# A change to a kernel

A Trainium2 kernel in raw Bass for eight cores. Each change is traced through the code before it is run; then its result is given, and at the end why.

## The inputs

From the reference program:

~~~python
kernel_name = 'mk_seq_postln_d1_jaxref_1024_0453b4'
def setup_inputs(seed: int = 0):
    np.random.seed(seed)
    _w = jnp.asarray
    def _L0_attn_setup():
        import jax, jax.numpy as jnp
        import numpy as np
        D_MODEL = 1024
        N_HEADS = 16
        D_LATENT = 256
        HEAD_DIM = D_MODEL // N_HEADS
        def apply_rope(x):
            B, T, H, D = x.shape
            inv_freq = 1.0 / 10000.0 ** (jnp.arange(0, D, 2, dtype=jnp.float32) / D)
            t = jnp.arange(T, dtype=jnp.float32)
            freqs = t[:, None] * inv_freq[None, :]
            sin_f = jnp.sin(freqs)[None, :, None, :]
            cos_f = jnp.cos(freqs)[None, :, None, :]
            x1, x2 = jnp.split(x, 2, axis=-1)
            return jnp.concatenate([x1 * cos_f - x2 * sin_f, x1 * sin_f + x2 * cos_f], axis=-1)
        key = jax.random.key(seed)
        ks = jax.random.split(key, 10)
        B, T = (4, 4096)
        s = lambda fan_in: 1.0 / np.sqrt(fan_in)
        return {'x': jax.random.normal(ks[0], (B, T, D_MODEL), dtype=jnp.float32), 'Wq': jax.random.normal(ks[1], (D_MODEL, D_MODEL), dtype=jnp.float32) * s(D_MODEL), 'bq': jnp.zeros((D_MODEL,), jnp.float32), 'Wdown': jax.random.normal(ks[2], (D_MODEL, D_LATENT), dtype=jnp.float32) * s(D_MODEL), 'bdown': jnp.zeros((D_LATENT,), jnp.float32), 'Wup': jax.random.normal(ks[3], (D_LATENT, 2 * D_MODEL), dtype=jnp.float32) * s(D_LATENT), 'bup': jnp.zeros((2 * D_MODEL,), jnp.float32), 'Wout': jax.random.normal(ks[4], (D_MODEL, D_MODEL), dtype=jnp.float32) * s(D_MODEL), 'bout': jnp.zeros((D_MODEL,), jnp.float32)}
    _L0_attn_in = _L0_attn_setup()
    def _L0_ffn_setup():
        import jax, jax.numpy as jnp
        import numpy as np
        DIM = 1024
        HIDDEN = 3072
        SCALE = 1.0 / 127.0
        def _dequant(w_int, dtype):
            return w_int.astype(dtype) * jnp.asarray(SCALE, dtype)
        key = jax.random.key(seed)
        k_x, k_g, k_u, k_d = jax.random.split(key, 4)
        x = jax.random.normal(k_x, (4, 2048, DIM), dtype=jnp.float32)
        w_gate = jax.random.randint(k_g, (HIDDEN, DIM), -127, 128, dtype=jnp.int32)
        w_up = jax.random.randint(k_u, (HIDDEN, DIM), -127, 128, dtype=jnp.int32)
        w_down = jax.random.randint(k_d, (DIM, HIDDEN), -127, 128, dtype=jnp.int32)
        return {'x': x, 'w_gate': w_gate, 'w_up': w_up, 'w_down': w_down}
    _L0_ffn_in = _L0_ffn_setup()
    _d = {
        "L0_attn_x": _L0_attn_in["x"],
        "L0_attn_Wq": _L0_attn_in["Wq"],
        "L0_attn_bq": _L0_attn_in["bq"],
        "L0_attn_Wdown": _L0_attn_in["Wdown"],
        "L0_attn_bdown": _L0_attn_in["bdown"],
        "L0_attn_Wup": _L0_attn_in["Wup"],
        "L0_attn_bup": _L0_attn_in["bup"],
        "L0_attn_Wout": _L0_attn_in["Wout"],
        "L0_attn_bout": _L0_attn_in["bout"],
        "L0_ffn_w_gate": _L0_ffn_in["w_gate"],
        "L0_ffn_w_up": _L0_ffn_in["w_up"],
        "L0_ffn_w_down": _L0_ffn_in["w_down"],
    }
    _x0 = _d["L0_attn_x"]
    _d["L0_attn_x"] = jax.random.normal(jax.random.fold_in(jax.random.key(seed), 1), (4, 8192, 1024), dtype=_x0.dtype)
    del _x0
    return _d
~~~

## The kernel

This version passes the check below. Parts that the changes do not touch are left out, as marked.

~~~python
import contextlib
import itertools
import numpy as np
import ml_dtypes
import concourse.bass as bass
import concourse.mybir as mybir
from concourse.bass_utils import run_bass_kernel_spmd
F32 = mybir.dt.float32
BF16 = mybir.dt.bfloat16
I32 = mybir.dt.int32
AF = mybir.ActivationFunctionType
ALU = mybir.AluOpType
AX = mybir.AxisListType
NCORES = 8
D = 1024
NH = 16
HD = 64
DL = 256
FF = 3072
TPC = 4096
ST = 512
NST = TPC // ST
NCH = TPC // 128
NB = 4
NM = FF // 128
EPS = 1e-5
SCL_FF = 1.0 / (127.0 * 127.0)
VALUES = [f"V{m}{n}" for m in range(4) for n in range(2)]
FIRST = [f"Q{j}" for j in range(8)] + ["L0", "L1"] + VALUES + [f"K{j}" for j in range(8)]
PART = {
# ... lines 31 to 35 left out
LEAD = 5
NQ = NM // 2
PRODUCTS = [
# ... lines 39 to 46 left out
WSUMS = [("A21", "A22", "add"), ("A11", "A22", "add"), ("A12", "A22", "subtract"), ("A11", "A12", "add"),
         ("A21", "A11", "subtract")]
XSUMS = [("B12", "B22", "subtract"), ("B11", "B22", "add"), ("B21", "B22", "add"), ("B21", "B11", "subtract"),
         ("B11", "B12", "add")]
WORDER = [q for q in range(NQ) if 2 * q > LEAD] + [q for q in range(NQ) if 2 * q <= LEAD]
NREP = NM - 2 * NQ + 2 * sum(2 * q <= LEAD for q in range(NQ))
def on_act(u):
    return {"L": 1, "V": 0, "Q": 2, "K": 2}[u[0]]
def build_units():
    units = [(0, u) for u in FIRST]
    span = {}
    for s in range(1, NST):
        for c in range(4):
            for part in range(2):
                a = len(units)
                units += [(s, u) for u in PART[c, part]]
                span[s - 1, c, part] = (a, len(units))
    act = list(itertools.accumulate(on_act(u) for _, u in units))
    dve = list(itertools.accumulate(u[0] == "V" for _, u in units))
    return units, span, act, dve
def build_nc():
    nc = bass.Bass("TRN2", target_bir_lowering=False)
    xt_d = nc.dram_tensor("xt", [NST, 128, 8 * ST], F32, kind="ExternalInput")
    xr_d = nc.dram_tensor("xr", [TPC, D], F32, kind="ExternalInput")
    wq_d = nc.dram_tensor("wq", [128, 8192], F32, kind="ExternalInput")
    wd_d = nc.dram_tensor("wd", [128, 2048], F32, kind="ExternalInput")
    wupk_d = nc.dram_tensor("wupk", [128, 2048], F32, kind="ExternalInput")
    wupv_d = nc.dram_tensor("wupv", [128, 2048], F32, kind="ExternalInput")
    wout_d = nc.dram_tensor("wout", [128, 8192], F32, kind="ExternalInput")
    wgu_d = nc.dram_tensor("wgu", [NM, 128, 2048], I32, kind="ExternalInput")
    wdn_d = nc.dram_tensor("wdn", [128, NM * 1024], I32, kind="ExternalInput")
    bias_d = nc.dram_tensor("bias", [128, 37], F32, kind="ExternalInput")
    bv_d = nc.dram_tensor("bv", [128, 1024], F32, kind="ExternalInput")
    bo_d = nc.dram_tensor("bo", [128, 1024], F32, kind="ExternalInput")
    odd_d = nc.dram_tensor("odd", [128, 16], I32, kind="ExternalInput")
    y_d = nc.dram_tensor("y", [TPC, D], F32, kind="ExternalOutput")
    v_s = [nc.dram_tensor(f"v_s{i}", [128, 4096], BF16) for i in range(2)]
    x1_s = nc.dram_tensor("x1_s", [TPC, D], BF16)
    wgu_s = nc.dram_tensor("wgu_s", [NM, 128, 2048], BF16)
    wst_s = nc.dram_tensor("wst_s", [NM, 128, 2560], BF16)
    units, span, act_upto, dve_upto = build_units()
    NU = len(units)
# ... lines 89 to 99 left out
    with ctx:
        def sb(name, shape, dt, where=ctx):
            return where.enter_context(nc.sbuf_tensor(name, shape, dt))
        def sem(name):
            return ctx.enter_context(nc.semaphore(name))
# ... lines 105 to 112 left out
        nmr = [sb(f"nmr{i}", [128, 1], F32) for i in range(2)]
        wo_f = sb("wo_f", [128, 8192], F32, stage0)
        wupv_f = sb("wupv_f", [128, 2048], F32, stage0)
        stage0.close()
# ... lines 117 to 119 left out
        x1t0 = sb("x1t0", [128, 8 * 1024], BF16)
        sil = [sb(f"sil{i}", [128, 512], BF16) for i in range(4)]
        th = [sb(f"th{i}", [128, 512], F32) for i in range(2)]
        qh0 = sb("qh0", [128, 4096], BF16, late)
# ... lines 124 to 144 left out
        x1b = [sb(f"x1b{i}", [128, 1024], BF16, late) for i in range(2)]
        bo = sb("bo_sb", [128, 1024], F32, late)
        wq = sb("wq_sb", [128, 8192], BF16, early)
        wd = sb("wd_sb", [128, 2048], BF16, early)
# ... lines 149 to 160 left out
        sums.close()
        gu_part = [[sb(f"gupart{i}{j}", [128, 512], F32, low) for j in range(4)] for i in range(2)]
        pad = sb("pad", [128, 6464 - 6144], BF16, low)
        w7 = w7 + [sb(f"w7{i}", [128, 3584], BF16, low) for i in range(2, 4)]
# ... lines 165 to 168 left out
        sp_ = ctx.enter_context(nc.psum_tensor("sp", [128, 2048], F32))
        pj = [ctx.enter_context(nc.psum_tensor(f"pj{i}", [128, 512], F32)) for i in range(4)]
        c_ld, bv_ld, bo_ld = sem("c_ld"), sem("bv_ld"), sem("bo_ld")
        xt0_ld = [sem(f"xt0_ld{c}") for c in range(4)]
        xt1_ld = [sem(f"xt1_ld{i}") for i in range(2)]
        wd_ld, wk_ld = [sem(f"wd_ld{i}") for i in range(2)], [sem(f"wk_ld{i}") for i in range(2)]
        wq_ld = [sem(f"wq_ld{j}") for j in range(8)]
        wv_ld = [sem(f"wv_ld{i}") for i in range(2)]
        wo_ld = [sem(f"wo_ld{j}") for j in range(8)]
        xt_ld = [sem(f"xt_ld{i}") for i in range(2)]
        xr_ld = [sem(f"xr_ld{i}") for i in range(4)]
        v0_st, v0_ld = sem("v0_st"), sem("v0_ld")
        v_st, v_ld = sem("v_st"), [sem(f"v_ld{i}") for i in range(2)]
        x1_st = [sem(f"x1_st{i}") for i in range(2)]
# ... lines 183 to 196 left out
        dve_res, dve_bn, dve_mv, act_x1 = sem("dve_res"), sem("dve_bn"), sem("dve_mv"), sem("act_x1")
        pool_ve, pool_rs, pool_nm = sem("pool_ve"), sem("pool_rs"), sem("pool_nm")
        pe_gu, act_th, dve_ga, act_sil = sem("pe_gu"), sem("act_th"), sem("dve_ga"), sem("act_sil")
        dve_h, pe_dn, dve_r2, act_y = sem("dve_h"), sem("pe_dn"), sem("dve_r2"), sem("act_y")
        dve_ws, dve_xs, pe_st, act_sn = sem("dve_ws"), sem("dve_xs"), sem("pe_st"), sem("act_sn")
        pool_uw, dve_tt, act_sg = sem("pool_uw"), sem("dve_tt"), sem("act_sg")
        spg = sp_[:, :].rearrange("p (n c t) -> p n c t", n=16, t=2)
        def sync_prog(sp):
            for c in range(4):
                sp.dma_start(xt_f[:, c * 1024:(c + 1) * 1024], xt_d[0, :, c * 1024:(c + 1) * 1024]).then_inc(xt0_ld[c], 16)
            for j in range(8):
                sp.dma_start(wq_f[:, j * 1024:(j + 1) * 1024], wq_d[:, j * 1024:(j + 1) * 1024]).then_inc(wq_ld[j], 16)
            for landed, dst, src in ((wd_ld, wd_f, wd_d), (wv_ld, wupv_f, wupv_d), (wk_ld, wupk_f, wupk_d)):
                for i in range(2):
                    sp.dma_start(dst[:, 1024 * i:1024 * (i + 1)], src[:, 1024 * i:1024 * (i + 1)]).then_inc(landed[i], 16)
                if dst is wd_f:
                    sp.dma_start(bv[:, :], bv_d[:, :]).then_inc(bv_ld, 16)
            for i, dst in enumerate((wd_f, wupk_f)):
                sp.wait_ge(dve_cast, 14 + 4 * i)
                sp.dma_start(dst[:, :], xt_d[1, :, 2048 * i:2048 * (i + 1)]).then_inc(xt1_ld[i], 16)
            for j in range(8):
                sp.dma_start(wo_f[:, j * 1024:(j + 1) * 1024], wout_d[:, j * 1024:(j + 1) * 1024]).then_inc(wo_ld[j], 16)
            sp.dma_start(bo[:, :], bo_d[:, :]).then_inc(bo_ld, 16)
            def rows(j):
                sp.dma_start(xb[j % 4][:, :], xr_d[128 * j:128 * (j + 1), :]).then_inc(xr_ld[j % 4], 16)
            def values_out(s):
                sp.wait_ge(dve_ring, dve_upto[vdone[s]])
                sp.dma_start(v_s[s % 2][:, :], vst[:, :]).then_inc(v_st, 16)
            def values_in(s):
                sp.wait_ge(v_st, 16 * s)
                if s >= 2:
                    sp.wait_ge(pe_av, 8 * (s - 1))
                sp.dma_start(vg[s % 2][:, :].rearrange("p (i e) -> p i e", i=16),
                             bass.AP(v_s[s % 2], 0, [[256, 128], [32768, 16], [1, 256]])).then_inc(v_ld[s % 2], 16)
            def gate_up(n):
                sp.dma_start(wgu[n % 4][:, :], wgu_s[n % NM, :, :]).then_inc(wgu_ld[n % 4], 16)
            def gate_up_next(n):
                if n - 4 < NM:
                    sp.wait_ge(pe_gu, 4 * (n - 3))
                if n >= 4 and (n - 4) // 2 in WORDER[:NQ - NREP // 2] or n - 4 >= NM:
                    sp.wait_ge(dve_ws, 5 * (WORDER.index((n - 4) // 2 % NQ) + 1))
                gate_up(n)
            def seven(j):
                q, up = divmod(j % NM, 2)
                if j >= 4:
                    sp.wait_ge(pe_st, 7 * (j - 3))
                dst = w7[j % 4]
                sp.dma_start(dst[:, 0:2560], wst_s[2 * q + up, :, :]).then_inc(w7_ld[j % 4], 16)
                sp.dma_start(dst[:, 2560:3072], wgu_s[2 * q, :, 1024 * up:1024 * up + 512]).then_inc(w7_ld[j % 4], 16)
                sp.dma_start(dst[:, 3072:3584],
                             wgu_s[2 * q + 1, :, 1024 * up + 512:1024 * up + 1024]).then_inc(w7_ld[j % 4], 16)
            for j in range(4):
                rows(j)
            for k in range(NCH + 3):
                s, c = divmod(k, 4)
                if c == 3 and s + 1 < NST:
                    values_in(s + 1)
                if c == 2 and s + 1 < NST:
                    values_out(s + 1)
                if k >= 3:
                    sp.wait_ge(act_x1, k - 2)
                    sp.dma_start(x1_s[128 * (k - 3):128 * (k - 2), :], x1b[(k - 3) % 2][:, :]).then_inc(
                        x1_st[(k - 3) % 2], 16)
                    if k + 1 < NCH:
                        rows(k + 1)
                if k == NCH - 8:
                    sp.wait_ge(x1_st[0], 16 * 4)
                    sp.wait_ge(x1_st[1], 16 * 4)
                    x1_block(sp, 0)
                if k == NCH - 6:
                    sp.wait_ge(wgu_cv, 16 * NM)
                    for n in range(4):
                        gate_up(n)
                if NCH - 4 <= k <= NCH:
                    n = k - (NCH - 4)
                    if n >= 1:
                        sp.wait_ge(pe_gu, 4 * n)
                        gate_up(n + 3)
            sp.wait_ge(x1_st[0], 16 * (NCH // 2))
            sp.wait_ge(x1_st[1], 16 * (NCH // 2))
            for n in range(3 + LEAD, NM + 4):
                gate_up_next(n)
            for b in range(NB):
# ... lines 280 to 282 left out
                for u in range(8):
# ... lines 284 to 287 left out
                    if n >= 2:
                        y_store(sp, n - 2)
                    if b + 1 < NB and u == 0:
                        if b == 0:
                            for i in range(NM + 4, NM + NREP):
                                gate_up_next(i)
                        else:
                            for j in range(NM * b, NM * b + 4):
                                seven(j)
                    if b + 1 < NB and u < 4:
                        x1_quarter(sp, b + 1, u)
                    if b == 0 and u == 3:
                        sp.wait_ge(ws_st, 16 * NQ)
                        for j in range(4):
# ... lines 302 to 306 left out
        def x1_block(sp, b):
            for q in range(4):
                x1_quarter(sp, b, q)
        def x1_quarter(sp, b, q):
            if b == 1:
                sp.wait_ge(pe_gu, 4 * NM)
            elif b:
                sp.wait_ge(pe_st, 7 * NM * (b - 1))
            t0 = 1024 * b + 256 * q
            sp.dma_start_transpose(
                x1t0[:, :].rearrange("p (c t) -> p c t", c=8)[:, :, 256 * q:256 * q + 256],
                x1_s[t0:t0 + 256, :]).then_inc(x1t_ld, 16)
        def y_store(sp, n):
            sp.wait_ge(act_y, n + 1)
            sp.dma_start(y_d[128 * n:128 * (n + 1), :], yb[n % 3][:, :]).then_inc(y_st[n % 3], 16)
        def gpsimd_prog(gp):
# ... lines 323 to 328 left out
            gp.dma_start(vg[0][:, :].rearrange("p (i e) -> p i e", i=16),
                         bass.AP(v_s[0], 0, [[256, 128], [32768, 16], [1, 256]])).then_inc(v0_ld, 16)
            gp.wait_ge(c_ld, 32)
            def norm(j):
                gp.wait_ge(dve_mv, j + 1)
                if j >= 2:
                    if j - 2 < NCH:
                        gp.wait_ge(act_x1, j - 1)
                    else:
                        gp.wait_ge(act_y, j - 1 - NCH)
                gp.tensor_scalar_add(ve[j % 2][:, :], mv[j % 2][:, 1:2], EPS).then_inc(pool_ve, 1)
# ... lines 340 to 344 left out
            def weight_sums_out(i):
                gp.wait_ge(dve_ws, 5 * (i + 1))
                gp.dma_start(wst_s[2 * WORDER[i]:2 * WORDER[i] + 2, :, :].rearrange("m p e -> p m e"),
                             ws[:, :].rearrange("p (m e) -> p m e", m=2)).then_inc(ws_st, 16)
            for k in range(NCH + 3):
                s, c = divmod(k, 4)
                if k < NCH and c == 0 and s + 2 < NST:
                    gp.wait_ge(pe_ring, xdone[s] + 1)
                    gp.dma_start(xt[s % 2][:, :], xt_d[s + 2, :, :]).then_inc(xt_ld[s % 2], 16)
                if 2 <= k < 2 + NM:
                    gp.dma_start(wgu_s[k - 2, :, :], wgu_d[k - 2, :, :]).then_inc(wgu_cv, 16)
                if 1 <= k <= NCH:
                    j = k - 1
                    if j == 0:
                        gp.wait_ge(bo_ld, 16)
                    gp.wait_ge(xr_ld[j % 4], 16 * (j // 4 + 1))
                    if k < NCH:
                        gp.wait_ge(act_pk, 4 * k + 1)
                    gp.tensor_add(xb[j % 4][:, :], xb[j % 4][:, :], bo[:, :]).then_inc(pool_xb, 1)
                if k < NCH:
                    gp.wait_ge(dve_wz, k + 1)
                    if k >= 2:
                        gp.wait_ge(dve_pt, k - 1)
                    gp.tensor_mul(
                        pr[k % 2][:, :].rearrange("p (n t g) -> p n t g", n=16, t=2),
                        ex[k % 2][:, :].rearrange("p (n g) -> p n g", n=16).unsqueeze(2).broadcast_to([128, 16, 2, 16]),
                        wz[k % 2][:, :].rearrange("p (n t) -> p n t", n=16).unsqueeze(3).broadcast_to([128, 16, 2, 16]),
                    ).then_inc(pool_pr, 1)
                if k >= 3:
                    norm(k - 3)
            gp.wait_ge(pe_o, 2 * NCH)
            gp.wait_ge(act_x1, NCH)
            gp.wait_ge(x1_st[0], 16 * (NCH // 2))
            gp.wait_ge(x1_st[1], 16 * (NCH // 2))
            for i in range(12):
                gp.wait_ge(pe_gu, 4 * (LEAD + i))
                gp.dma_start(wdn[:, 2048 * i:2048 * (i + 1)], wdn_d[:, 2048 * i:2048 * (i + 1)]).then_inc(wdn_ld, 16)
                if i >= 12 - (NQ - NREP // 2):
                    weight_sums_out(i - 12 + NQ - NREP // 2)
            for i in range(NQ - NREP // 2, NQ):
                weight_sums_out(i)
            for b in range(NB):
                if b:
                    for j in range(max(NM * (b - 1), 0), NM * b):
                        p3, p2, p1, p0 = gu_part[j % 2]
                        gp.wait_ge(act_sn, 3 * j + 2)
                        gp.tensor_sub(p0[:, :], p3[:, :], p2[:, :]).then_inc(pool_uw, 1)
                        gp.wait_ge(act_sn, 3 * j + 3)
                        gp.wait_ge(pool_uw, 2 * j + 1)
                        gp.tensor_add(p0[:, :], p1[:, :], p0[:, :]).then_inc(pool_uw, 1)
                for j in range(NCH + 8 * b, NCH + 8 * b + 8):
                    norm(j)
        banks = [[sp_[:, 512 * i:512 * (i + 1)] for i in range(4)], [p[:, :] for p in pj]]
        def tensor_prog(pe):
            def unit(n):
                s, u = units[n]
                out = pj[n % 4]
                if n >= 4:
                    pe.wait_ge(act_ring, act_upto[n - 4])
                    if dve_upto[n - 4]:
                        pe.wait_ge(dve_ring, dve_upto[n - 4])
                if u == "L0" and s == 1:
                    pe.wait_ge(dve_cast, 22)
                elif u == "L0" and s:
                    pe.wait_ge(xt_ld[s % 2], 16 * (s // 2))
                if u[0] == "L":
# ... lines 411 to 416 left out
                elif u[0] == "V":
# ... lines 418 to 421 left out
                    for c in range(2):
                        mm = pe.matmul(out[:, :], lat[:, c * ST + m * 128:c * ST + (m + 1) * 128],
                                       wupv[:, c * 1024 + half * 512:c * 1024 + (half + 1) * 512],
                                       start=(c == 0), stop=(c == 1))
                else:
                    j, nc_ = int(u[1]), 8 if u[0] == "Q" else 2
                    w, src = (wq, xt[s % 2]) if u[0] == "Q" else (wupk, lat)
                    if s == 0:
                        pe.wait_ge(dve_cast, 5 + j if u[0] == "Q" else 17 + j // 4)
                    if u[0] == "K":
                        pe.wait_ge(act_ring, act_upto[place[s, "L1"]])
# ... lines 433 to 439 left out
                mm.then_inc(pe_ring, 1)
            def gate_up(n, i, bank):
                up, t = divmod(i, 2)
                for c in range(8):
                    mm = pe.matmul(bank[i], wgu[n % 4][:, up * 1024 + c * 128:up * 1024 + (c + 1) * 128],
                                   x1t0[:, c * 1024 + 512 * t:c * 1024 + 512 * (t + 1)],
                                   start=(c == 0), stop=(c == 7))
                mm.then_inc(pe_gu, 1)
            def seven(b, j):
                if j % NM == 0:
                    pe.wait_ge(x1t_ld, 64 * (b + 1))
                    pe.wait_ge(dve_xs, 5 * b)
                pe.wait_ge(w7_ld[j % 4], 48 * (j // 4 + 1))
                w = w7[j % 4]
                x4 = x1t0[:, :].rearrange("p (c z t) -> p c z t", c=8, z=2)
                for i, (a, x, k) in enumerate(PRODUCTS):
                    if i < 4:
                        if j % NM < 2:
                            pe.wait_ge(dve_r2, 16 * (b - 1) + 12 + 4 * (j % 2))
                        else:
                            pe.wait_ge(dve_tt, 6 * (j - 2) + (3, 5, 6, 1)[k])
                    else:
                        pe.wait_ge(act_sn, 3 * j + k + 1)
                    wa = {"A11": 2560, "A22": 3072}[a] if isinstance(a, str) else 512 * a
                    for c in range(4):
                        rhs = (x4[:, c, 0] if x == "B11" else x4[:, 4 + c, 1] if x == "B22"
                               else xs[:, 2048 * x + 512 * c:2048 * x + 512 * (c + 1)])
                        mm = pe.matmul(banks[j % 2][k], w[:, wa + 128 * c:wa + 128 * (c + 1)], rhs,
                                       start=(c == 0), stop=(c == 3))
                    mm.then_inc(pe_st, 1)
            def lead(m, i):
                if m == 0 and i == 0:
                    pe.wait_ge(x1t_ld, 64)
                    pe.wait_ge(act_ring, act_upto[-1])
                    pe.wait_ge(dve_ring, dve_upto[-1])
                if i == 0:
                    pe.wait_ge(wgu_ld[m % 4], 16 * (m // 4 + 1))
                if m:
                    pe.wait_ge(dve_ga if i < 2 else dve_h, 2 * (m - 1) + i % 2 + 1)
                gate_up(m, i, banks[1])
            for n in range(len(FIRST)):
                unit(n)
            for k in range(NCH + 2):
# ... lines 483 to 499 left out
                if (s, c, 0) in span:
                    for n in range(*span[s, c, 0]):
                        unit(n)
                elif k - (NCH - 4) in range(LEAD):
                    for i in range(2):
                        lead(k - (NCH - 4), i)
                if 1 <= k <= NCH:
# ... lines 507 to 511 left out
                    if sj:
                        pe.wait_ge(v_ld[sj % 2], 16 * ((sj + 1) // 2))
                    else:
                        pe.wait_ge(v0_ld, 16)
                    pe.wait_ge(dve_z, 4 * (j + 1))
                    if j >= 1:
# ... lines 518 to 544 left out
                if (s, c, 1) in span:
                    for n in range(*span[s, c, 1]):
                        unit(n)
                elif k - (NCH - 4) in range(LEAD):
                    for i in range(2, 4):
                        lead(k - (NCH - 4), i)
            pe.wait_ge(act_ot, 2 * NCH)
            pe.wait_ge(dve_res, 2 * NCH)
            for b in range(NB):
                for m in range(LEAD, NM if b == 0 else 0):
                    pe.wait_ge(wgu_ld[m % 4], 16 * (m // 4 + 1))
                    for i in range(4):
                        up, t = divmod(i, 2)
                        if m >= LEAD + 2:
                            pe.wait_ge(dve_h if up else act_sil, 2 * (m - 2 - (0 if up else LEAD)) + t + 1)
                        elif m == LEAD + 1:
                            pe.wait_ge(dve_h, 2 * LEAD)
                        gate_up(m, i, banks[(m - LEAD) % 2])
                for j in range(max(NM * (b - 1), 0), NM * b):
                    seven(b, j)
                if b == 0:
                    pe.wait_ge(wdn_ld, 16 * 12)
                pe.wait_ge(dve_h, 2 * NM * (b + 1))
                for u in range(8):
                    for i in range(2):
                        n = 16 * b + 2 * u + i
                        if u >= 4:
                            pe.wait_ge(dve_r2, n - 7)
                        for e in range(NM):
                            mm = pe.matmul(banks[u // 2 % 2][(2 * u + i) % 4],
                                           h[:, e * 1024 + 128 * u:e * 1024 + 128 * (u + 1)],
                                           wdn[:, e * 1024 + 512 * i:e * 1024 + 512 * (i + 1)],
                                           start=(e == 0), stop=(e == NM - 1))
                        mm.then_inc(pe_dn, 1)
        def head_of(buf, par, j):
            return buf[:, :].rearrange("p (m e) -> p m e", e=32)[:, :, 16 * par + 2 * j:16 * par + 2 * j + 2]
        def head_in(bank, par):
            return bank[:, 256 * par:256 * (par + 1)].rearrange("p (m e) -> p m e", e=2)
        def scalar_prog(act):
            act.preload_act_table(AF.Exp)
            act.dma_start(bias[:, :], bias_d[:, :]).then_inc(c_ld, 16)
            act.dma_start(odd[:, :], odd_d[:, :]).then_inc(c_ld, 16)
            act.wait_ge(c_ld, 32)
            def unit(n):
                s, u = units[n]
                if u[0] == "V":
                    return
                act.wait_ge(pe_ring, n + 1)
                if u[0] == "L":
                    m = int(u[1])
                    if s and m == 0:
                        act.wait_ge(pe_ring, max(done[s - 1], vdone[s - 1]) + 1)
                    act.activation(lat[:, m * ST:(m + 1) * ST], pj[n % 4][:, :], AF.Identity,
                                   bias=bl[:, m:m + 1]).then_inc(act_ring, 1)
                    return
                j = int(u[1])
                if j == 0 and s >= 2:
                    act.wait_ge(pe_s, 4 * (s - 1))
                buf, b_ = (kh, bk) if u[0] == "K" else (qh, bq)
                for par in range(2):
                    act.activation(head_of(buf[s % 2], par, j), head_in(pj[n % 4], par), AF.Identity,
                                   bias=b_[:, 8 * par + j:8 * par + j + 1]).then_inc(act_ring, 1)
            def x1(j):
                act.wait_ge(pool_nm, j + 1)
                if j >= 2:
                    act.wait_ge(x1_st[j % 2], 16 * (j // 2))
                act.activation(x1b[j % 2][:, :], xb[j % 4][:, :], AF.Identity, bias=nmr[j % 2][:, :],
                               scale=rstd[j % 2][:, :]).then_inc(act_x1, 1)
            def tanh(m, t):
                act.wait_ge(pe_gu, 4 * m + t + 1)
                if m:
                    act.wait_ge(dve_h, 2 * (m - 1) + t + 1)
                act.activation(th[t][:, :], banks[1][t], AF.Tanh, scale=0.5 / 127.0).then_inc(act_th, 1)
            for n in range(len(FIRST)):
                unit(n)
            for k in range(NCH + 3):
                s, c = divmod(k, 4)
                part = [n for n in range(*span[s, c, 0])] if (s, c, 0) in span else []
                if k < NCH:
                    act.wait_ge(pe_s, k + 1)
# ... lines 625 to 637 left out
                    for n in part:
                        if n not in first:
                            unit(n)
                if k - (NCH - 4) in range(LEAD):
                    for t in range(2):
                        tanh(k - (NCH - 4), t)
# ... lines 644 to 651 left out
                            sp_[:, 1024 + 512 * hf:1024 + 512 * (hf + 1)].rearrange("p (m j e) -> p m j e", j=8, e=2),
                            AF.Copy).then_inc(act_ot, 1)
                if k < 2:
                    for j in range(4 * k, 4 * k + 4):
                        act.wait_ge(wo_ld[j], 16)
                        act.activation(wout[:, j * 1024:(j + 1) * 1024], wo_f[:, j * 1024:(j + 1) * 1024],
                                       AF.Copy).then_inc(act_cast, 1)
                if k >= 3 and c != 3:
                    x1(k - 3)
                if (s, c, 1) in span:
                    for n in range(*span[s, c, 1]):
                        unit(n)
                if k >= 3 and c == 3:
                    x1(k - 3)
            act.preload_act_table(AF.Silu)
            def snap(j, i):
                if j % 2:
                    act.wait_ge(dve_h, 2 * NM + 2 * (j - 1))
                if j < 2 and i == 0:
                    act.wait_ge(ws_st, 16 * NQ)
                act.wait_ge(pe_st, 7 * j + i + 1)
                act.activation(gu_part[j % 2][i][:, :], banks[j % 2][i], AF.Copy).then_inc(act_sn, 1)
            def silu(j, i):
                q = j // 2
                if q:
                    act.wait_ge(dve_h, 2 * NM + 4 * (q - 1) + i + 1)
                else:
                    act.wait_ge(dve_h, 2 * NM)
                act.wait_ge(dve_tt, 6 * j + (2, 4, 5, 6)[i])
                act.activation(sil[i][:, :], gu_part[0][i][:, :], AF.Silu, scale=1.0 / 127.0).then_inc(act_sg, 1)
            for b in range(NB):
                for m in range(LEAD, NM if b == 0 else 0):
                    for t in range(2):
                        act.wait_ge(pe_gu, 4 * m + t + 1)
                        if m >= LEAD + 2:
                            act.wait_ge(dve_h, 2 * (m - 2) + t + 1)
                        act.activation(sil[2 * (m % 2) + t][:, :], banks[(m - LEAD) % 2][t], AF.Silu,
                                       scale=1.0 / 127.0).then_inc(act_sil, 1)
                for j in range(max(NM * (b - 1), 0), NM * b, 2):
                    for i in range(3):
                        snap(j, i)
                    for i in range(4):
                        silu(j, i)
                    for i in range(3):
                        snap(j + 1, i)
                for u in range(8):
                    j = NCH + 8 * b + u
                    n = 8 * b + u
                    act.wait_ge(pool_nm, j + 1)
                    act.activation(yb[n % 3][:, :], yb[n % 3][:, :], AF.Identity, bias=nmr[j % 2][:, :],
                                   scale=rstd[j % 2][:, :]).then_inc(act_y, 1)
        def vector_prog(v):
            pieces = ([(xt0_ld[c], xt[0], xt_f, c * 1024, (c + 1) * 1024) for c in range(4)]
                      + [(wq_ld[j], wq, wq_f, 1024 * j, 1024 * (j + 1)) for j in range(8)]
                      + [(wd_ld[i], wd, wd_f, 1024 * i, 1024 * (i + 1)) for i in range(2)]
                      + [(wv_ld[i], wupv, wupv_f, 1024 * i, 1024 * (i + 1)) for i in range(2)]
                      + [(wk_ld[i], wupk, wupk_f, 1024 * i, 1024 * (i + 1)) for i in range(2)])
            for landed, dst, src, a, b in pieces:
                v.wait_ge(landed, 16)
                v.tensor_copy(dst[:, a:b], src[:, a:b]).then_inc(dve_cast, 1)
            v.wait_ge(c_ld, 32)
            v.wait_ge(bv_ld, 16)
            def unit(n):
                s, u = units[n]
                if u[0] != "V":
                    return
                m, half = int(u[1]), int(u[2])
                if s and m == 0 and half == 0:
                    if s == 1:
                        v.wait_ge(v0_st, 16)
                    else:
                        v.wait_ge(v_st, 16 * (s - 1))
                v.wait_ge(pe_ring, n + 1)
# ... lines 725 to 728 left out
            def norm(j, src):
                for i in range(2):
                    v.wait_ge(dve_res if j < NCH else dve_r2, 2 * (j % NCH) + i + 1)
                    if j >= 2:
                        v.wait_ge(dve_mv, j - 1)
                    v.bn_stats(st6[j % 2][:, 6 * i:6 * i + 6], src[:, 512 * i:512 * (i + 1)]).then_inc(dve_bn, 1)
                v.wait_ge(dve_bn, 2 * j + 2)
                if j >= 2:
                    v.wait_ge(pool_nm, j - 1)
                v.bn_aggr(mv[j % 2][:, :], st6[j % 2][:, :]).then_inc(dve_mv, 1)
            def lead(m, t):
                v.wait_ge(act_th, 2 * m + t + 1)
                v.scalar_tensor_tensor(th[t][:, :], th[t][:, :], 1.0, banks[1][t], ALU.add, ALU.mult).then_inc(dve_ga, 1)
                v.wait_ge(dve_ga, 2 * m + t + 1)
                v.wait_ge(pe_gu, 4 * m + 2 + t + 1)
                if m == 0:
                    v.wait_ge(pe_s, NCH - 4)
                v.scalar_tensor_tensor(h[:, m * 1024 + 512 * t:m * 1024 + 512 * (t + 1)], th[t][:, :], 0.5 / 127.0,
                                       banks[1][2 + t], ALU.mult, ALU.mult).then_inc(dve_h, 1)
            for n in range(len(FIRST)):
                unit(n)
# ... lines 750 to 755 left out
            for k in range(NCH + 3):
# ... lines 757 to 791 left out
                for n in range(2):
# ... lines 793 to 798 left out
                    if k < NCH:
# ... lines 800 to 802 left out
                        for q in range(2 * n, 2 * n + 2):
                            v.tensor_copy(
                                zb[i][32 * q:32 * q + 32, :].rearrange("p (n e) -> p n e", n=16)[:, :, 32 * q:32 * q + 32],
                                pt[i][32 * q:32 * q + 32, :].rearrange("p (n e) -> p n e", n=16)).then_inc(dve_z, 1)
                if k - (NCH - 4) in range(LEAD):
                    for t in range(2):
                        lead(k - (NCH - 4), t)
# ... lines 810 to 817 left out
            def weight_sums(i):
                q = WORDER[i]
                n = 2 * q + (NM if i >= NQ - NREP // 2 else 0)
                for r in range(2):
                    v.wait_ge(wgu_ld[(n + r) % 4], 16 * ((n + r) // 4 + 1))
                if i:
                    v.wait_ge(ws_st, 16 * i)
                a = [wgu[(n + r) % 4][:, :].rearrange("p (m f e) -> p m f e", m=2, f=2) for r in range(2)]
                quarter = {"A11": a[0][:, :, 0], "A12": a[0][:, :, 1], "A21": a[1][:, :, 0], "A22": a[1][:, :, 1]}
                for r, (x, y, op) in enumerate(WSUMS):
                    v.tensor_tensor(ws[:, :].rearrange("p (m r e) -> p m r e", m=2, r=5)[:, :, r], quarter[x], quarter[y],
                                    ALU.add if op == "add" else ALU.subtract).then_inc(dve_ws, 1)
            def x_sums(b):
                v.wait_ge(x1t_ld, 64 * (b + 1))
                x4 = x1t0[:, :].rearrange("p (f c z t) -> p f c z t", f=2, c=4, z=2)
                quarter = {f"B{f + 1}{z + 1}": x4[:, f, :, z] for f in range(2) for z in range(2)}
                for r, (x, y, op) in enumerate(XSUMS):
                    v.tensor_tensor(xs[:, 2048 * r:2048 * (r + 1)].rearrange("p (c t) -> p c t", c=4), quarter[x],
                                    quarter[y], ALU.add if op == "add" else ALU.subtract).then_inc(dve_xs, 1)
            def quarters(j):
                p3, p2, p1, p0 = gu_part[j % 2]
                m5, m4, m6, m7 = banks[j % 2]
                v.wait_ge(pool_uw, 2 * j + 2)
                v.wait_ge(pe_st, 7 * j + 4)
                v.tensor_add(p1[:, :], m7, p1[:, :]).then_inc(dve_tt, 1)
                v.wait_ge(pe_st, 7 * j + 5)
                v.tensor_add(p3[:, :], m5, p3[:, :]).then_inc(dve_tt, 1)
                v.wait_ge(dve_tt, 6 * j + 1)
                v.tensor_sub(p1[:, :], p1[:, :], m5).then_inc(dve_tt, 1)
                v.wait_ge(pe_st, 7 * j + 6)
                v.tensor_add(p2[:, :], m4, p2[:, :]).then_inc(dve_tt, 1)
                v.wait_ge(dve_tt, 6 * j + 3)
                v.tensor_add(p1[:, :], m4, p1[:, :]).then_inc(dve_tt, 1)
                v.wait_ge(pe_st, 7 * j + 7)
                v.tensor_add(p0[:, :], m6, p0[:, :]).then_inc(dve_tt, 1)
            def hidden(j, i):
                q = j // 2 % NQ
                row, t = ((0, 1), (1, 0), (0, 0), (1, 1))[i]
                v.wait_ge(act_sg, 2 * (j - 1) + i + 1)
                a = (2 * q + row) * 1024 + 512 * t
                v.tensor_mul(h[:, a:a + 512], sil[i][:, :], gu_part[1][i][:, :]).then_inc(dve_h, 1)
            for b in range(NB):
                if b:
                    v.wait_ge(pe_dn, 16 * b)
                for m in range(LEAD, NM if b == 0 else 0):
                    for t in range(2):
                        v.wait_ge(act_sil, 2 * (m - LEAD) + t + 1)
                        v.wait_ge(pe_gu, 4 * m + 2 + t + 1)
                        v.tensor_mul(h[:, m * 1024 + 512 * t:m * 1024 + 512 * (t + 1)], sil[2 * (m % 2) + t][:, :],
                                     banks[(m - LEAD) % 2][2 + t]).then_inc(dve_h, 1)
                    if m % 2 and m // 2 in WORDER[:NQ - NREP // 2]:
                        weight_sums(WORDER.index(m // 2))
                for j in range(max(NM * (b - 1), 0), NM * b, 2):
                    quarters(j)
                    quarters(j + 1)
                    v.wait_ge(dve_tt, 6 * (j + 2))
                    for i in range(4):
                        hidden(j + 1, i)
                for u in range(8):
                    n = 8 * b + u
                    if b == 0 and u < NREP // 2:
                        weight_sums(NQ - NREP // 2 + u)
                    if b + 1 < NB and u == 7:
                        x_sums(b + 1)
                    v.wait_ge(x1r_ld[n % 3], 16 * (n // 3 + 1))
                    if n >= 3:
                        v.wait_ge(y_st[n % 3], 16 * (n // 3))
                    for i in range(2):
                        v.wait_ge(pe_dn, 2 * n + i + 1)
                        v.scalar_tensor_tensor(yb[n % 3][:, 512 * i:512 * (i + 1)], banks[u // 2 % 2][(2 * u + i) % 4],
                                               SCL_FF, x1r[n % 3][:, 512 * i:512 * (i + 1)], ALU.mult,
                                               ALU.add).then_inc(dve_r2, 1)
# ... lines 890 to 898 left out
def _lhsT_pieces(W):
    K, M = W.shape
    kc, mt = K // 128, M // 128
    return np.ascontiguousarray(
        W.reshape(kc, 128, mt, 128).transpose(1, 2, 0, 3).reshape(128, mt * kc * 128))
def _rhs_pieces(W):
    K, N = W.shape
    return np.ascontiguousarray(W.reshape(K // 128, 128, N).transpose(1, 0, 2).reshape(128, K // 128 * N))
def kernel(L0_attn_x, L0_attn_Wq, L0_attn_bq, L0_attn_Wdown, L0_attn_bdown,
# ... lines 908 to 916 left out
    Wo = np.asarray(L0_attn_Wout, dtype=np.float32)
    bo = np.asarray(L0_attn_bout, dtype=np.float32)
    wg = np.asarray(L0_ffn_w_gate, dtype=np.int32)
    wu = np.asarray(L0_ffn_w_up, dtype=np.int32)
# ... lines 921 to 941 left out
    common = dict(
        wq=_lhsT_pieces(Wq), wd=_lhsT_pieces(Wd), wupk=_lhsT_pieces(wk), wupv=_rhs_pieces(wv),
        wout=_rhs_pieces(Wo), wgu=wgu, wdn=_rhs_pieces(np.ascontiguousarray(wdn.T)),
        bias=bias, bv=np.ascontiguousarray(np.tile(bv[None, :], (128, 1))),
        bo=np.ascontiguousarray(np.tile(bo[None, :], (128, 1))), odd=odd,
# ... lines 947 to 962 left out
~~~

## The check

Each version is built for the chip and then run in the instruction-level simulator with its race detector on. The run must end, and the outputs must be finite and agree with the reference within bounds. A version can fail by a data race, a semaphore race, a deadlock, NaN or inf, wrong values, a read of memory that it has not written, or a refusal by the build. The simulator fills memory that was never written with NaN and refuses most reads of bytes that still belong to an earlier tile.

## Change 1, to the kernel above

~~~diff
--- before.py
+++ after.py
@@ -214,9 +214,10 @@
             for i, dst in enumerate((wd_f, wupk_f)):
                 sp.wait_ge(dve_cast, 14 + 4 * i)
                 sp.dma_start(dst[:, :], xt_d[1, :, 2048 * i:2048 * (i + 1)]).then_inc(xt1_ld[i], 16)
-            for j in range(8):
-                sp.dma_start(wo_f[:, j * 1024:(j + 1) * 1024], wout_d[:, j * 1024:(j + 1) * 1024]).then_inc(wo_ld[j], 16)
-            sp.dma_start(bo[:, :], bo_d[:, :]).then_inc(bo_ld, 16)
+            def output_weights(a, b):
+                for j in range(a, b):
+                    sp.dma_start(wo_f[:, j * 1024:(j + 1) * 1024],
+                                 wout_d[:, j * 1024:(j + 1) * 1024]).then_inc(wo_ld[j], 16)
             def rows(j):
                 sp.dma_start(xb[j % 4][:, :], xr_d[128 * j:128 * (j + 1), :]).then_inc(xr_ld[j % 4], 16)
             def values_out(s):
@@ -245,7 +246,12 @@
                 sp.dma_start(dst[:, 2560:3072], wgu_s[2 * q, :, 1024 * up:1024 * up + 512]).then_inc(w7_ld[j % 4], 16)
                 sp.dma_start(dst[:, 3072:3584],
                              wgu_s[2 * q + 1, :, 1024 * up + 512:1024 * up + 1024]).then_inc(w7_ld[j % 4], 16)
-            for j in range(4):
+            output_weights(0, 4)
+            sp.wait_ge(v0_ld, 16)
+            sp.dma_start(bo[:, :], bo_d[:, :]).then_inc(bo_ld, 16)
+            rows(0)
+            output_weights(4, 8)
+            for j in range(1, 4):
                 rows(j)
             for k in range(NCH + 3):
                 s, c = divmod(k, 4)
@@ -377,7 +383,7 @@
             gp.wait_ge(x1_st[0], 16 * (NCH // 2))
             gp.wait_ge(x1_st[1], 16 * (NCH // 2))
             for i in range(12):
-                gp.wait_ge(pe_gu, 4 * (LEAD + i))
+                gp.wait_ge(pe_gu, 4 * (LEAD + 2 * i // 3))
                 gp.dma_start(wdn[:, 2048 * i:2048 * (i + 1)], wdn_d[:, 2048 * i:2048 * (i + 1)]).then_inc(wdn_ld, 16)
                 if i >= 12 - (NQ - NREP // 2):
                     weight_sums_out(i - 12 + NQ - NREP // 2)
@@ -457,7 +463,10 @@
                         if j % NM < 2:
                             pe.wait_ge(dve_r2, 16 * (b - 1) + 12 + 4 * (j % 2))
                         else:
-                            pe.wait_ge(dve_tt, 6 * (j - 2) + (3, 5, 6, 1)[k])
+                            if j % 2:
+                                pe.wait_ge(dve_h, 2 * NM + 2 * (j - 3) + (1, 2, 4, 3)[k])
+                            else:
+                                pe.wait_ge(dve_tt, 6 * (j - 2) + (3, 5, 6, 1)[k])
                     else:
                         pe.wait_ge(act_sn, 3 * j + k + 1)
                     wa = {"A11": 2560, "A22": 3072}[a] if isinstance(a, str) else 512 * a
@@ -564,13 +573,15 @@
                     seven(b, j)
                 if b == 0:
                     pe.wait_ge(wdn_ld, 16 * 12)
-                pe.wait_ge(dve_h, 2 * NM * (b + 1))
+                pe.wait_ge(dve_h, 2 * NM * (b + 1) - 4)
                 for u in range(8):
                     for i in range(2):
                         n = 16 * b + 2 * u + i
                         if u >= 4:
                             pe.wait_ge(dve_r2, n - 7)
                         for e in range(NM):
+                            if u == 0 and i == 0 and e == NM - 2:
+                                pe.wait_ge(dve_h, 2 * NM * (b + 1))
                             mm = pe.matmul(banks[u // 2 % 2][(2 * u + i) % 4],
                                            h[:, e * 1024 + 128 * u:e * 1024 + 128 * (u + 1)],
                                            wdn[:, e * 1024 + 512 * i:e * 1024 + 512 * (i + 1)],
@@ -677,7 +688,7 @@
                     act.wait_ge(dve_h, 2 * NM + 4 * (q - 1) + i + 1)
                 else:
                     act.wait_ge(dve_h, 2 * NM)
-                act.wait_ge(dve_tt, 6 * j + (2, 4, 5, 6)[i])
+                act.wait_ge(dve_tt, 6 * j + (3, 5, 4, 6)[i])
                 act.activation(sil[i][:, :], gu_part[0][i][:, :], AF.Silu, scale=1.0 / 127.0).then_inc(act_sg, 1)
             for b in range(NB):
                 for m in range(LEAD, NM if b == 0 else 0):
@@ -690,10 +701,10 @@
                 for j in range(max(NM * (b - 1), 0), NM * b, 2):
                     for i in range(3):
                         snap(j, i)
+                    for i in range(3):
+                        snap(j + 1, i)
                     for i in range(4):
                         silu(j, i)
-                    for i in range(3):
-                        snap(j + 1, i)
                 for u in range(8):
                     j = NCH + 8 * b + u
                     n = 8 * b + u
@@ -837,25 +848,27 @@
             def quarters(j):
                 p3, p2, p1, p0 = gu_part[j % 2]
                 m5, m4, m6, m7 = banks[j % 2]
+                q11, q12, q21, q22 = (m7, m5, m4, m6) if j % 2 else (p1[:, :], p3[:, :], p2[:, :], p0[:, :])
+                v.wait_ge(act_sn, 3 * j + 3)
                 v.wait_ge(pool_uw, 2 * j + 2)
                 v.wait_ge(pe_st, 7 * j + 4)
                 v.tensor_add(p1[:, :], m7, p1[:, :]).then_inc(dve_tt, 1)
+                v.wait_ge(dve_tt, 6 * j + 1)
                 v.wait_ge(pe_st, 7 * j + 5)
-                v.tensor_add(p3[:, :], m5, p3[:, :]).then_inc(dve_tt, 1)
-                v.wait_ge(dve_tt, 6 * j + 1)
                 v.tensor_sub(p1[:, :], p1[:, :], m5).then_inc(dve_tt, 1)
+                v.tensor_add(q12, m5, p3[:, :]).then_inc(dve_tt, 1)
+                v.wait_ge(dve_tt, 6 * j + 2)
                 v.wait_ge(pe_st, 7 * j + 6)
-                v.tensor_add(p2[:, :], m4, p2[:, :]).then_inc(dve_tt, 1)
-                v.wait_ge(dve_tt, 6 * j + 3)
-                v.tensor_add(p1[:, :], m4, p1[:, :]).then_inc(dve_tt, 1)
+                v.tensor_add(q11, m4, p1[:, :]).then_inc(dve_tt, 1)
+                v.tensor_add(q21, m4, p2[:, :]).then_inc(dve_tt, 1)
                 v.wait_ge(pe_st, 7 * j + 7)
-                v.tensor_add(p0[:, :], m6, p0[:, :]).then_inc(dve_tt, 1)
+                v.tensor_add(q22, m6, p0[:, :]).then_inc(dve_tt, 1)
             def hidden(j, i):
                 q = j // 2 % NQ
                 row, t = ((0, 1), (1, 0), (0, 0), (1, 1))[i]
                 v.wait_ge(act_sg, 2 * (j - 1) + i + 1)
                 a = (2 * q + row) * 1024 + 512 * t
-                v.tensor_mul(h[:, a:a + 512], sil[i][:, :], gu_part[1][i][:, :]).then_inc(dve_h, 1)
+                v.tensor_mul(h[:, a:a + 512], sil[i][:, :], banks[1][(0, 1, 3, 2)[i]]).then_inc(dve_h, 1)
             for b in range(NB):
                 if b:
                     v.wait_ge(pe_dn, 16 * b)
~~~

### Trace

**Step 1. Hunks in order.**
- sync_prog: the `wo_f` loads become `output_weights(a, b)`, split 0-4 and 4-8. `bo` waits `v0_ld` 16, and `rows(0)` moves ahead of the second half.
- gpsimd: the `wdn` load gate becomes `4 * (LEAD + 2 * i // 3)`.
- seven: odd j with j % 24 >= 2 waits on `dve_h` instead of `dve_tt`.
- Down projection: the gate on `dve_h` drops by 4, and the full count is awaited only at u=0, i=0, e=22.
- silu: new `dve_tt` counts.
- Activation loop: `snap(j+1)` moves before the silus.
- quarters: new order. For odd j the results go into `banks[1]`, and a wait on `act_sn` is added.
- hidden: the second input is read from `banks[1]`.

**Step 2. Can the new `v0_ld` wait block the sync queue?** `v0_ld` is raised by the gpsimd load of `vg[0]`, which precedes `norm` and the k loop. The value units need `xt`, `wd`, `wupv` and `bv`, whose loads are all issued earlier. Activation needs `wo_ld` only inside its k loop, after FIRST. Gpsimd waits `bo_ld` at k=1, after it has issued the `v0_ld` load. The printed lines show no cycle; gpsimd's first lines are left out. Each `wo_ld[j]` and `xr_ld[0]` still gets its 16, and `bo` is loaded later than before.

**Step 3. `wdn` gate.** `2*i//3` gives 0,0,1,2,2,3,4,4,5,6,6,7, so the gates run from `pe_gu` 20 to 48. Four waits above the loop (`pe_o`, `act_x1` and both `x1_st`) remain. Where `wdn` lies is in left-out lines, so nothing rests on that. NREP is 6, so sums 0..8 go out at i=3..11. Sum 0 waits for `dve_ws` 5, after m=7, which needs no `wdn`. No cycle arises.

**Step 4. Do the new `dve_tt` positions match their waiters?** In order: 1 is p1 += m7; 2 is p1 -= m5; 3 is q12 from m5; 4 is q11 from m4; 5 is q21 from m4; 6 is q22 from m6. For even j, the last reads of banks k=0,1,2,3 are 3,5,6,1, equal to the tuple in `seven`. The silus read p3,p2,p1,p0, which are finished at 3,5,4,6, equal to the new tuple. These agree.

**Step 5. Odd j.** The outputs are q12 in m5 (index 0), q21 in m4 (1), q11 in m7 (3) and q22 in m6 (2). `hidden` reads `(0, 1, 3, 2)[i]` with rows (0,1),(1,0),(0,0),(1,1), which match. Each add has one PSUM input and one SBUF input, and an fp32 PSUM output is legal for VectorE. `hidden` has one PSUM input, also legal. For j=3, the waits are 48+0+(1,2,4,3)[k]: bank 0 is read by hidden 0, bank 1 by 1, bank 3 by 2 and bank 2 by 3, giving counts 1,2,4,3. For j=23 the base is 48+40=88, the count before the hiddens of j=21. Correct.

**Step 6. Does moving `snap(j+1)` make a cycle?** It waits `dve_h` 48+2j, the previous pair, and `pe_st` 7(j+1)+i+1. PE's `seven(j+1)` needs only the previous pair's hiddens and these snaps. Silu(j) then needs quarters(j), which needs PE and gpsimd only. No cycle. `gu_part[1]` was last read by quarters(j-1), before those hiddens.

**Step 7. VectorE overwriting m5 and m4 after reading them.** `tensor_sub` reads m5 and the next add writes m5 with no wait between; q21 likewise follows q11's read of m4. These are write-after-read pairs on one engine. The Trainium skill says ScalarE and VectorE queues are strict FIFO and that the next VectorE op does not start until the pipe empties, but that an unheld next op starts earlier. Its measured staleness concerns read-after-write. The reads of p1 and the overwrite of m7 have `dve_tt` waits. This is left as a minor doubt.

**Step 8. The lowered down-projection gate.** `pe.wait_ge(dve_h, 2 * NM * (b + 1) - 4)` gives 44 at b=0. The operands `h` for e=0..21 are covered: 44 increments are m=0..21. e=22 and 23 wait for 48. But the old wait of 48 also guarded the output bank. At u=0, i=0 the output is `banks[u // 2 % 2][(2 * u + i) % 4]` = `banks[0][0]`, and e=0 with start=True overwrites it. Who still reads `banks[0][0]`?

For m=23, `banks[(m - LEAD) % 2]` is `banks[18 % 2]` = `banks[0]`. Activation reads `banks[0][0]` in its silu for m=23, t=0, after `pe_gu` 93 and `dve_h` 43, and raises `act_sil` to 37. What makes PE know that this read ended?
- PE's waits on Activation and VectorE before `gate_up` for m=23 are `act_sil` 33 and 34 (i=0,1) and `dve_h` 43 and 44 (i=2,3). All concern m=21.
- `dve_h` 44 is raised by the m=21 product, whose VectorE work precedes any wait on `act_sil` 37.
- `wdn_ld` 192: the last load follows `weight_sums_out(7)`, which is pair 10, ready after m=21.
- The wait for 48 stands at e=22, after 22 matmuls have written the bank.

No line orders the silu read against the e=0 write. `banks[0][0]` is one PSUM bank, so it is a read against a write of the same bytes by two engines.

**Step 9. The same gate for b=1.** It is 92. Hiddens of j=21 make it true, before VectorE begins `quarters(22)`, which reads m5 = `banks[0][0]`. Does `seven(23)` close this? Its first four products wait `dve_h` 89..92. The other three wait `act_sn` 70..72, from `snap(23, i)`, which wait `dve_h` 92 and `pe_st`. Because snap(23) now precedes the silus of 22, it no longer follows `dve_tt` of 22. So `quarters(22)` is also unordered with the u=0 matmul. The old wait for 96 closed it, since the last hiddens follow both quarters in VectorE's queue. The i=1 matmul and later ones come after the full wait, so they are safe.

**Step 10. How likely is visible damage?** At b=0, PE runs 24 more matmuls after gate t=0 before the write, so the silu probably finishes in time and the values may be right. The missing ordering does not depend on that, and the check has a race detector.

**Step 11. Weighing.** The remapped counts and operands of steps 4 to 6 hold, and the load reordering shows no cycle. The fault is the gate of step 8, met first at b=0: `dve_h` 44 covers the `h` operands but not the bank `banks[0][0]`, which Activation reads for m=23. Step 9 repeats it in each later block against VectorE. Forecast: a data race on a PSUM bank.

Verdict before the run: it fails with a data race (chance of passing: 8 in 100).

### Result

The version failed with a data race.

~~~text
PsumBankConflict: PSUM bank conflict (core 0): PE WRITE(sp) and the earlier Activation READ(sp) both use PSUM bank 0, partitions 0-31, and nothing orders them: the earlier instruction is Activation instruction #585 and engine PE is only synchronized with Activation instructions through #582.
Prior Instruction I-13870 : ACT Activation out=[dt.bfloat16@sil2_set:[[512, 128], [1, 512]]] in=[dt.float32@sp_set:[[2048, 128], [1, 512]], 0, 0.007874015748031496, 0] func=ActivationFunctionType.Silu  update:S[act_sil]++1
Current Instruction I-8569 :  PE Matmult out=[dt.float32@sp_set:[[2048, 128], [1, 512]]] in=[dt.bfloat16@wdn_sb_set:[[24576, 128], [1, 512]], dt.bfloat16@h_set:[[24576, 128], [1, 128]]] start_tensor_calc=True stop_tensor_calc=False tile_size=(128, 128) tile_position=(0, 0) 
~~~

## Trying a fix

Step 8, with its sequel in step 9, found this: Activation #585 is the m=23, t=0 silu read of `sp` bank 0, whose increment makes `act_sil` 37. PE, synchronized only through #582, starts the down projection's first write there after `dve_h` 44. Both steps' readers need a wait.

~~~diff
--- before.py
+++ after.py
@@ -574,4 +574,7 @@
                 if b == 0:
                     pe.wait_ge(wdn_ld, 16 * 12)
+                    pe.wait_ge(act_sil, 2 * (NM - LEAD) - 1)
+                else:
+                    pe.wait_ge(dve_tt, 6 * (NM * b - 2) + 3)
                 pe.wait_ge(dve_h, 2 * NM * (b + 1) - 4)
                 for u in range(8):
~~~

`act_sil` 37 is raised by the reported read itself. For b=1, `dve_tt` 135 is the third increment of `quarters(22)`, its last use of `banks[0][0]`; the formula moves by 144 per block. Neither producer needs the down projection, so no cycle appears, and the early gate stays. The run stopped before `quarters` was exercised, so its same-engine overwrites of m5 and m4, or a placement in a left-out line, may still show a second fault. Chance of passing: 82 in 100.

The patched version failed with a data race.

~~~text
RaceCondition: Single-core race (core 0)
WRITE(gupart00) without proper synchronization with prior op READ(gupart00) which is Activation instruction #601, but this WRITE is only synchronized with Activation instructions through #600.
Prior Instruction I-13913 : ACT Activation out=[dt.bfloat16@sil0_set:[[512, 128], [1, 512]]] in=[dt.float32@gupart00_set:[[512, 128], [1, 512]], 0, 0.007874015748031496, 0] func=ActivationFunctionType.Silu  update:S[act_sg]++1
Current Instruction I-13924 : ACT Activation out=[dt.float32@gupart00_set:[[512, 128], [1, 512]]] in=[dt.float32@sp_set:[[2048, 128], [1, 512]], 0, 1, 0] func=ActivationFunctionType.Copy  update:S[act_sn]++1
~~~

### A second try, on top of the first

The bank fault is gone, and one that it hid shows. Counting from #585, the eight `yb` activations are #587 to #594, snaps 0 and 1 are #595 to #600, `silu(0, 0)` is #601, and the current instruction is `snap(2, 0)`. Its `pe_st` 15 carries Activation's progress only through the snaps of j=1, #600. With `snap(j + 1, i)` after the silus, that chain covered them; the change's reordering cut it. Queue order alone does not satisfy the detector for these two Activation instructions. An even snap must wait for the silu that read its buffer: `act_sg` 2(j-2)+i+1. This keeps the new order. Odd `quarters` has the same slip: `q12` overwrites m5 after `tensor_sub` reads it, and `q21` overwrites m4 after the `q11` add. Waits on `dve_tt` 6j+2 and 6j+4 mend those.

~~~diff
--- before.py
+++ after.py
@@ -682,4 +682,6 @@
                 if j % 2:
                     act.wait_ge(dve_h, 2 * NM + 2 * (j - 1))
+                elif j:
+                    act.wait_ge(act_sg, 2 * (j - 2) + i + 1)
                 if j < 2 and i == 0:
                     act.wait_ge(ws_st, 16 * NQ)
@@ -860,8 +862,9 @@
                 v.wait_ge(pe_st, 7 * j + 5)
                 v.tensor_sub(p1[:, :], p1[:, :], m5).then_inc(dve_tt, 1)
+                v.wait_ge(dve_tt, 6 * j + 2)
                 v.tensor_add(q12, m5, p3[:, :]).then_inc(dve_tt, 1)
-                v.wait_ge(dve_tt, 6 * j + 2)
                 v.wait_ge(pe_st, 7 * j + 6)
                 v.tensor_add(q11, m4, p1[:, :]).then_inc(dve_tt, 1)
+                v.wait_ge(dve_tt, 6 * j + 4)
                 v.tensor_add(q21, m4, p2[:, :]).then_inc(dve_tt, 1)
                 v.wait_ge(pe_st, 7 * j + 7)
~~~

Each new wait counts increments of instructions earlier in its own queue, so none can deadlock. Four silus per pair give `act_sg` 1 to 4 for j=0, so `snap(2, i)` awaits i+1, the reader of its own buffer. Pool's write of p0 follows through `act_sn`, which now comes after all four silus. The `dve_tt` order and totals stay, so every remapped count still fits. Left-out lines and the later blocks, which have not run yet, remain the risk. Chance of passing: 85 in 100.

The patched version passed the check.

The run confirms that no fault the check detects is left; the patched version was not run on a chip. The `act_sg` wait removes the second fault that the check reports and keeps the new order. Three other silus stand between that read and the rewrite in Activation's in-order queue, and nothing shown says that a chip would go wrong there without the wait. No message named a VectorE pair, so "the same slip" is unproven there; at even j, where `q12` and `q21` are `gu_part` buffers, the two `dve_tt` waits add more order than needed.

## Why change 1 failed

By the Trainium skill, two engines on one PSUM bank and quadrant must be ordered; before the change the `dve_h` wait for 48 did that, since VectorE's last products wait for `act_sil` 37 and 38. The second rule is the check's: in Activation's queue too, a rewrite like this one needs a wait that covers the buffer's last read, or an explicit drain. On a chip the first fault can raise `PSUM_COLLISION` or replace data still to be read, depending on timing, not run.

The trace in hindsight. The forecast named the first fault rightly. Step 8 decided it: `banks[0][0]`, `act_sil` 37 against 34, and gate 44 all recount. Step 6 missed the second fault: it asked about a cycle and about `gu_part[1]`, but not who still reads `gu_part[0]` when the next even `snap` writes it.

Step 6 is also false twice, harmlessly. "needs PE and gpsimd only": `quarters(j)` also has `v.wait_ge(act_sn, 3 * j + 3)`, though `snap(j)` precedes `silu(j)`. "needs only the previous pair's hiddens and these snaps": `seven` also waits `w7_ld`, and `dve_r2` when j % NM < 2.

Step 9's fault recounts (gate 92, `act_sn` 70 to 72); no run reported it, and the patched version closes it with `dve_tt`. Step 7's doubt was never reported either; the patched version puts `dve_tt` waits there. Step 2 rested partly on left-out gpsimd lines.

To carry over. When a semaphore gate is lowered because fewer input operands are needed, check which PSUM banks the writes behind it reach, and whether the waits that remain still cover the other engines' last reads and writes of those banks. When instructions of one queue are reordered, check also which buffer rewrites were ordered only through the old sequence.
